# First full version of a fused DLRM tower in raw Bass: table gathers, interaction block and top MLP over five hand-synchronised engine streams

A Trainium2 kernel in raw Bass, reviewed for correctness before it was run.

## The reference

~~~python
import numpy as np
import jax
import jax.numpy as jnp
def _softmax(x, axis=-1):
    return jax.nn.softmax(x, axis=axis)
def _gelu(x):
    return jax.nn.gelu(x, approximate=True)
def _silu(x):
    return jax.nn.silu(x)
def _sigmoid(x):
    return jax.nn.sigmoid(x)
def _layernorm(x, axis=-1, eps=1e-05):
    m = jnp.mean(x, axis=axis, keepdims=True)
    v = jnp.var(x, axis=axis, keepdims=True)
    return (x - m) / jnp.sqrt(v + eps)
def _scatter_add(tgt, idx, src, axis=0):
    return tgt.at[idx].add(src)
def _segment_sum(src, seg, n):
    return jax.ops.segment_sum(src, seg, n)
kernel_name = 'mk_dlrm_tower_d1_rec_r8_cffe1a'
def setup_inputs(seed: int=0):
    np.random.seed(seed)
    _w = jnp.asarray
    def _rec_inputs():
        import jax
        import jax.numpy as jnp
        _tk = jax.random.key(seed)
        ids = jnp.stack([jax.random.randint(jax.random.fold_in(_tk, 200 + f), (2048,), 0, v, jnp.int32) for f, v in enumerate([125000, 125000, 12500, 125000, 1250, 1000, 12500, 1250, 1000, 1000, 1000, 1000, 1250, 1250, 1000, 1250, 12500, 12500, 12500, 1000, 12500, 1000, 1000, 12500, 1000, 12500])], axis=1)
        tbl_0 = 0.05 * jax.random.normal(jax.random.fold_in(_tk, 500 + 0), (125000, 64), jnp.float32)
        tbl_1 = 0.05 * jax.random.normal(jax.random.fold_in(_tk, 500 + 1), (125000, 64), jnp.float32)
        tbl_2 = 0.05 * jax.random.normal(jax.random.fold_in(_tk, 500 + 2), (12500, 64), jnp.float32)
        tbl_3 = 0.05 * jax.random.normal(jax.random.fold_in(_tk, 500 + 3), (125000, 64), jnp.float32)
        tbl_4 = 0.05 * jax.random.normal(jax.random.fold_in(_tk, 500 + 4), (1250, 64), jnp.float32)
        tbl_5 = 0.05 * jax.random.normal(jax.random.fold_in(_tk, 500 + 5), (1000, 64), jnp.float32)
        tbl_6 = 0.05 * jax.random.normal(jax.random.fold_in(_tk, 500 + 6), (12500, 64), jnp.float32)
        tbl_7 = 0.05 * jax.random.normal(jax.random.fold_in(_tk, 500 + 7), (1250, 64), jnp.float32)
        tbl_8 = 0.05 * jax.random.normal(jax.random.fold_in(_tk, 500 + 8), (1000, 64), jnp.float32)
        tbl_9 = 0.05 * jax.random.normal(jax.random.fold_in(_tk, 500 + 9), (1000, 64), jnp.float32)
        tbl_10 = 0.05 * jax.random.normal(jax.random.fold_in(_tk, 500 + 10), (1000, 64), jnp.float32)
        tbl_11 = 0.05 * jax.random.normal(jax.random.fold_in(_tk, 500 + 11), (1000, 64), jnp.float32)
        tbl_12 = 0.05 * jax.random.normal(jax.random.fold_in(_tk, 500 + 12), (1250, 64), jnp.float32)
        tbl_13 = 0.05 * jax.random.normal(jax.random.fold_in(_tk, 500 + 13), (1250, 64), jnp.float32)
        tbl_14 = 0.05 * jax.random.normal(jax.random.fold_in(_tk, 500 + 14), (1000, 64), jnp.float32)
        tbl_15 = 0.05 * jax.random.normal(jax.random.fold_in(_tk, 500 + 15), (1250, 64), jnp.float32)
        tbl_16 = 0.05 * jax.random.normal(jax.random.fold_in(_tk, 500 + 16), (12500, 64), jnp.float32)
        tbl_17 = 0.05 * jax.random.normal(jax.random.fold_in(_tk, 500 + 17), (12500, 64), jnp.float32)
        tbl_18 = 0.05 * jax.random.normal(jax.random.fold_in(_tk, 500 + 18), (12500, 64), jnp.float32)
        tbl_19 = 0.05 * jax.random.normal(jax.random.fold_in(_tk, 500 + 19), (1000, 64), jnp.float32)
        tbl_20 = 0.05 * jax.random.normal(jax.random.fold_in(_tk, 500 + 20), (12500, 64), jnp.float32)
        tbl_21 = 0.05 * jax.random.normal(jax.random.fold_in(_tk, 500 + 21), (1000, 64), jnp.float32)
        tbl_22 = 0.05 * jax.random.normal(jax.random.fold_in(_tk, 500 + 22), (1000, 64), jnp.float32)
        tbl_23 = 0.05 * jax.random.normal(jax.random.fold_in(_tk, 500 + 23), (12500, 64), jnp.float32)
        tbl_24 = 0.05 * jax.random.normal(jax.random.fold_in(_tk, 500 + 24), (1000, 64), jnp.float32)
        tbl_25 = 0.05 * jax.random.normal(jax.random.fold_in(_tk, 500 + 25), (12500, 64), jnp.float32)
        _rk = jax.random.fold_in(_tk, 7)
        r_dense_t = 7.22013e-05 + 1.00017 * jax.random.normal(jax.random.fold_in(_rk, 101), (2048, 256), jnp.float32)
        W_top1 = 0.0360844 * jax.random.normal(jax.random.fold_in(_tk, 801), (768, 512), jnp.float32)
        W_top2 = 0.0441942 * jax.random.normal(jax.random.fold_in(_tk, 802), (512, 256), jnp.float32)
        W_top3 = 0.0625 * jax.random.normal(jax.random.fold_in(_tk, 803), (256, 1), jnp.float32)
        b_top1 = jnp.zeros((512,), jnp.float32)
        b_top2 = jnp.zeros((256,), jnp.float32)
        return (r_dense_t, ids, tbl_0, tbl_1, tbl_2, tbl_3, tbl_4, tbl_5, tbl_6, tbl_7, tbl_8, tbl_9, tbl_10, tbl_11, tbl_12, tbl_13, tbl_14, tbl_15, tbl_16, tbl_17, tbl_18, tbl_19, tbl_20, tbl_21, tbl_22, tbl_23, tbl_24, tbl_25, W_top1, b_top1, W_top2, b_top2, W_top3)
    r_dense_t, ids, tbl_0, tbl_1, tbl_2, tbl_3, tbl_4, tbl_5, tbl_6, tbl_7, tbl_8, tbl_9, tbl_10, tbl_11, tbl_12, tbl_13, tbl_14, tbl_15, tbl_16, tbl_17, tbl_18, tbl_19, tbl_20, tbl_21, tbl_22, tbl_23, tbl_24, tbl_25, W_top1, b_top1, W_top2, b_top2, W_top3 = _rec_inputs()
    def _L0_rec_setup():
        import jax, jax.numpy as jnp
        import numpy as np
        EPS = 1e-05
        NI = 33
        TRIL_I, TRIL_J = np.tril_indices(NI, k=-1)
        def layer_norm(x, g, b):
            m = jnp.mean(x, axis=-1, keepdims=True)
            v = jnp.mean(jnp.square(x - m), axis=-1, keepdims=True)
            return (x - m) * jax.lax.rsqrt(v + EPS) * g + b
        key = jax.random.key(seed)
        ks = jax.random.split(key, 8)
        B, D_DENSE, N_SP, D_SP = (4096, 256, 26, 64)
        E, PROJ, MAXD, NFLAT = (128, 32, 512, 528)
        dense_t = jax.random.normal(ks[0], (B, D_DENSE), dtype=jnp.float32)
        sparse_t = jax.random.normal(ks[1], (B, N_SP, D_SP), dtype=jnp.float32)
        Wd = jax.random.normal(ks[2], (E, D_DENSE), dtype=jnp.float32) / np.sqrt(D_DENSE)
        Ws = jax.random.normal(ks[3], (E, D_SP), dtype=jnp.float32) / np.sqrt(D_SP)
        Wsi = jax.random.normal(ks[4], (PROJ, N_SP), dtype=jnp.float32) / np.sqrt(N_SP)
        Wl = jax.random.normal(ks[5], (MAXD, NFLAT), dtype=jnp.float32) / np.sqrt(NFLAT)
        gd = jnp.ones((E,), jnp.float32)
        bd = jnp.zeros((E,), jnp.float32)
        gs = jnp.ones((E,), jnp.float32)
        bs = jnp.zeros((E,), jnp.float32)
        gsi = jnp.ones((PROJ,), jnp.float32)
        bsi = jnp.zeros((PROJ,), jnp.float32)
        gl = jnp.ones((MAXD,), jnp.float32)
        bl = jnp.zeros((MAXD,), jnp.float32)
        return {'dense_t': dense_t, 'sparse_t': sparse_t, 'Wd': Wd, 'gd': gd, 'bd': bd, 'Ws': Ws, 'gs': gs, 'bs': bs, 'Wsi': Wsi, 'gsi': gsi, 'bsi': bsi, 'Wl': Wl, 'gl': gl, 'bl': bl, 'dims_in_use': 384}
    _L0_rec_all = _L0_rec_setup()
    _L0_rec_in = {k: v for k, v in _L0_rec_all.items() if k in ('Wd', 'gd', 'bd', 'Ws', 'gs', 'bs', 'Wsi', 'gsi', 'bsi', 'Wl', 'gl', 'bl')}
    del _L0_rec_all
    return {'r_dense_t': r_dense_t, 'ids': ids, 'tbl_0': tbl_0, 'tbl_1': tbl_1, 'tbl_2': tbl_2, 'tbl_3': tbl_3, 'tbl_4': tbl_4, 'tbl_5': tbl_5, 'tbl_6': tbl_6, 'tbl_7': tbl_7, 'tbl_8': tbl_8, 'tbl_9': tbl_9, 'tbl_10': tbl_10, 'tbl_11': tbl_11, 'tbl_12': tbl_12, 'tbl_13': tbl_13, 'tbl_14': tbl_14, 'tbl_15': tbl_15, 'tbl_16': tbl_16, 'tbl_17': tbl_17, 'tbl_18': tbl_18, 'tbl_19': tbl_19, 'tbl_20': tbl_20, 'tbl_21': tbl_21, 'tbl_22': tbl_22, 'tbl_23': tbl_23, 'tbl_24': tbl_24, 'tbl_25': tbl_25, 'W_top1': W_top1, 'b_top1': b_top1, 'W_top2': W_top2, 'b_top2': b_top2, 'W_top3': W_top3, 'L0_rec_Wd': _L0_rec_in['Wd'], 'L0_rec_gd': _L0_rec_in['gd'], 'L0_rec_bd': _L0_rec_in['bd'], 'L0_rec_Ws': _L0_rec_in['Ws'], 'L0_rec_gs': _L0_rec_in['gs'], 'L0_rec_bs': _L0_rec_in['bs'], 'L0_rec_Wsi': _L0_rec_in['Wsi'], 'L0_rec_gsi': _L0_rec_in['gsi'], 'L0_rec_bsi': _L0_rec_in['bsi'], 'L0_rec_Wl': _L0_rec_in['Wl'], 'L0_rec_gl': _L0_rec_in['gl'], 'L0_rec_bl': _L0_rec_in['bl']}
def reference(r_dense_t, ids, tbl_0, tbl_1, tbl_2, tbl_3, tbl_4, tbl_5, tbl_6, tbl_7, tbl_8, tbl_9, tbl_10, tbl_11, tbl_12, tbl_13, tbl_14, tbl_15, tbl_16, tbl_17, tbl_18, tbl_19, tbl_20, tbl_21, tbl_22, tbl_23, tbl_24, tbl_25, W_top1, b_top1, W_top2, b_top2, W_top3, L0_rec_Wd, L0_rec_gd, L0_rec_bd, L0_rec_Ws, L0_rec_gs, L0_rec_bs, L0_rec_Wsi, L0_rec_gsi, L0_rec_bsi, L0_rec_Wl, L0_rec_gl, L0_rec_bl):
    import jax
    import jax.numpy as jnp
    def _L0_rec_ref(dense_t, sparse_t, Wd, gd, bd, Ws, gs, bs, Wsi, gsi, bsi, Wl, gl, bl, dims_in_use):
        import jax, jax.numpy as jnp
        import numpy as np
        EPS = 1e-05
        NI = 33
        TRIL_I, TRIL_J = np.tril_indices(NI, k=-1)
        def layer_norm(x, g, b):
            m = jnp.mean(x, axis=-1, keepdims=True)
            v = jnp.mean(jnp.square(x - m), axis=-1, keepdims=True)
            return (x - m) * jax.lax.rsqrt(v + EPS) * g + b
        x = layer_norm(dense_t @ Wd.T, gd, bd)
        y = layer_norm(jnp.einsum('bnd,ed->bne', sparse_t, Ws), gs, bs)
        y = jnp.einsum('bne,pn->bep', y, Wsi)
        y = layer_norm(y, gsi, bsi)
        y = jnp.swapaxes(y, 1, 2)
        T = jnp.concatenate([x[:, None, :], y], axis=1)
        Z = jnp.einsum('bnd,bmd->bnm', T, T)
        Zflat = Z[:, TRIL_I, TRIL_J]
        out = layer_norm(Zflat @ Wl.T, gl, bl)
        maxd = out.shape[-1]
        mask = (jnp.arange(maxd) < dims_in_use).astype(out.dtype)
        return out * mask
    e = jnp.stack([tbl_0[ids[:, 0]], tbl_1[ids[:, 1]], tbl_2[ids[:, 2]], tbl_3[ids[:, 3]], tbl_4[ids[:, 4]], tbl_5[ids[:, 5]], tbl_6[ids[:, 6]], tbl_7[ids[:, 7]], tbl_8[ids[:, 8]], tbl_9[ids[:, 9]], tbl_10[ids[:, 10]], tbl_11[ids[:, 11]], tbl_12[ids[:, 12]], tbl_13[ids[:, 13]], tbl_14[ids[:, 14]], tbl_15[ids[:, 15]], tbl_16[ids[:, 16]], tbl_17[ids[:, 17]], tbl_18[ids[:, 18]], tbl_19[ids[:, 19]], tbl_20[ids[:, 20]], tbl_21[ids[:, 21]], tbl_22[ids[:, 22]], tbl_23[ids[:, 23]], tbl_24[ids[:, 24]], tbl_25[ids[:, 25]]], axis=1)
    z = _L0_rec_ref(r_dense_t, e, L0_rec_Wd, L0_rec_gd, L0_rec_bd, L0_rec_Ws, L0_rec_gs, L0_rec_bs, L0_rec_Wsi, L0_rec_gsi, L0_rec_bsi, L0_rec_Wl, L0_rec_gl, L0_rec_bl, 384)
    z = z.reshape(z.shape[0], -1)
    h = jnp.concatenate([z, r_dense_t], axis=1)
    h = jnp.maximum(h @ W_top1 + b_top1, 0.0)
    h = jnp.maximum(h @ W_top2 + b_top2, 0.0)
    y = h @ W_top3
    return y
_drawn_inputs = setup_inputs
def setup_inputs(seed=0):
    import zlib
    import numpy as np
    out = dict(_drawn_inputs(seed))
    spreads = {'b_top1': (0.0, 0.1),
     'b_top2': (0.0, 0.1),
     'L0_rec_gd': (1.0, 0.6),
     'L0_rec_bd': (0.0, 0.8),
     'L0_rec_gs': (1.0, 0.6),
     'L0_rec_bs': (0.0, 0.1),
     'L0_rec_gsi': (1.0, 0.2),
     'L0_rec_bsi': (0.0, 0.1),
     'L0_rec_gl': (1.0, 0.2),
     'L0_rec_bl': (0.0, 0.1)}
    factors = {}
    for name, (base, spread) in spreads.items():
        noise = np.random.default_rng([zlib.crc32(name.encode()), seed]).standard_normal(out[name].shape)
        drawn = base * np.exp(spread * noise) if base else spread * noise
        out[name] = jnp.asarray(drawn.astype(out[name].dtype))
    for name, factor in factors.items():
        out[name] = (out[name] * factor).astype(out[name].dtype)
    return out
~~~

## The kernel

A first version; none has passed the check yet.

The kernel runs the whole tower in one launch: embedding gathers, three layer norms, feature interaction, the 528-wide layer with its norm, and the three-layer MLP. The means of the `gs` and `gsi` norms are removed by centring the weights (`ws_c` and `wsi_c`). The `gsi`/`bsi` affine terms are folded into `wl_sb` and an extra weight block `w9`, so the interaction matmuls work on plain normalised features. Sixteen tiles of 128 examples flow through eight chunks each, with projection, combination and interaction one chunk apart and the MLP trailing by one or two tiles. The middle twelve tiles run in a per-engine `Fori`; the first two and the tail are unrolled.

~~~python
import concourse.bass as bass
import numpy as np
from concourse import mybir
from contextlib import ExitStack
BATCH = 2048
NF = 26
DSP = 64
E = 128
PROJ = 32
DD = 256
MAXD = 512
USED = 384
H1, H2 = 512, 256
EPS = 1e-5
P = 128
TILE = 128
TILES = BATCH // TILE
GROUP = 4
CHUNK = 4 * GROUP
CHUNKS = TILE // CHUNK
ROWS = GROUP * NF
COLS = PROJ + 2
QB = PROJ // 4
ZK = QB + 1
UK = USED // P
DK = DD // P
PIECES = [(0, 4), (4, 7), (7, 10), (10, 13)]
SLOTS = TILE // 4
MOVES = 4 * 4 + 2 * 4 + 1
_FIELDS = [("ident", P), ("ident_sum", P), ("delta_p", PROJ), ("delta_q", QB * PROJ), ("bsi_p", 1),
           ("bsi_q", QB), ("gsi_p", 1), ("gsi_q", QB), ("gsi_free", PROJ), ("ws", E), ("wsi", P),
           ("gs", E), ("gd", 1), ("bd", 1), ("gl", UK), ("bl", UK), ("b1", H1 // P), ("b2", H2 // P),
           ("w3", H2 // P), ("wd", DK * E)]
FIELD = {}
NPAR = 0
for _name, _width in _FIELDS:
    FIELD[_name] = (NPAR, NPAR + _width)
    NPAR += _width
def build(nc, tables, ids, params, bs_row, dense_t, wl, w1, w2, out):
    fp32 = mybir.dt.float32
    i32 = mybir.dt.int32
    ALU = mybir.AluOpType
    ACT = mybir.ActivationFunctionType
    AX = mybir.AxisListType
    with ExitStack() as ctx:
        def sb(name, shape, dt=fp32):
            return ctx.enter_context(nc.sbuf_tensor(name, shape, dt))
        def bank(name):
            return ctx.enter_context(nc.psum_tensor(name, [P, 512], fp32))
        def sem(name):
            return ctx.enter_context(nc.semaphore(name))
        par = sb("par", [P, NPAR])
        wl_sb = sb("wl_sb", [P, ZK, MAXD])
        w9 = sb("w9", [P, MAXD])
        w1_sb = sb("w1_sb", [P, UK + DK, H1])
        w2_sb = sb("w2_sb", [P, H1 // P, H2])
        dense_sb = sb("dense_sb", [P, DK, BATCH])
        fold = sb("fold", [P, ZK, P])
        ws_c = sb("ws_c", [P, E])
        wsi_c = sb("wsi_c", [P, P])
        gg = sb("gg", [P, QB])
        means = sb("means", [P, 8])
        ones = sb("ones", [P, PROJ])
        eps_sb = sb("eps_sb", [P, 1])
        x_stats = sb("x_stats", [P, TILES, 6])
        x_mv = sb("x_mv", [P, TILES, 2])
        x_sd = sb("x_sd", [P, TILES])
        x_rs = sb("x_rs", [P, TILES])
        x_t = sb("x_t", [P, BATCH])
        x_sum = sb("x_sum", [P, BATCH])
        idx = [sb(f"idx{i}", [P, NF], i32) for i in range(2)]
        emb = [sb(f"emb{i}", [P, NF, DSP]) for i in range(2)]
        emb_t = [sb(f"emb_t{i}", [P, TILE, NF]) for i in range(2)]
        feat = [sb(f"feat{i}", [P, TILE, COLS]) for i in range(2)]
        sq_y = [sb(f"sq_y{i}", [P, 512]) for i in range(2)]
        ss_y = [sb(f"ss_y{i}", [P, 4]) for i in range(2)]
        sd_y = [sb(f"sd_y{i}", [P, 4]) for i in range(2)]
        rs_y = [sb(f"rs_y{i}", [P, 4]) for i in range(2)]
        y_sb = [sb(f"y_sb{i}", [P, 4, E]) for i in range(2)]
        sq_u = [sb(f"sq_u{i}", [P, 512]) for i in range(2)]
        ss_u = [sb(f"ss_u{i}", [P, CHUNK]) for i in range(2)]
        sd_u = [sb(f"sd_u{i}", [P, CHUNK]) for i in range(2)]
        rs_u = [sb(f"rs_u{i}", [P, CHUNK]) for i in range(2)]
        z_stage = [sb(f"z_stage{i}", [P, 4, SLOTS, QB]) for i in range(2)]
        z_extra = [sb(f"z_extra{i}", [P, 2, SLOTS]) for i in range(2)]
        z_k = [sb(f"z_k{i}", [P, 4, SLOTS, QB]) for i in range(2)]
        z_9 = [sb(f"z_9{i}", [P, 4, SLOTS]) for i in range(2)]
        zn = sb("zn", [P, USED])
        l_stats = sb("l_stats", [P, 6])
        l_mv = sb("l_mv", [P, 2])
        l_sd = sb("l_sd", [P, 1])
        l_rs = sb("l_rs", [P, 1])
        zn_t = sb("zn_t", [P, UK, TILE])
        h1_t = sb("h1_t", [P, H1 // P, TILE])
        h2_t = sb("h2_t", [P, H2 // P, TILE])
        out_sb = sb("out_sb", [1, BATCH])
        xn = feat[0][:, :, :].rearrange("p a b -> p (a b)")[:, 0:BATCH].rearrange("p (t e) -> p t e", t=TILES)
        p_y = [bank(f"p_y{i}") for i in range(2)]
        p_u = [bank(f"p_u{i}") for i in range(2)]
        p_z = [bank(f"p_z{i}") for i in range(2)]
        p_t = bank("p_t")
        p_o = bank("p_o")
        def F(name, lo=0, hi=P):
            a, b = FIELD[name]
            return par[lo:hi, a:b]
        s_par = sem("s_par")
        s_dense = sem("s_dense")
        s_wl = sem("s_wl")
        s_w12 = sem("s_w12")
        s_bsrow = sem("s_bsrow")
        s_idx = [sem(f"s_idx{i}") for i in range(2)]
        s_gather = [sem(f"s_gather{i}") for i in range(2)]
        s_clear = sem("s_clear")
        s_xmm = sem("s_xmm")
        s_xstat = sem("s_xstat")
        s_xmv = sem("s_xmv")
        s_xsd = sem("s_xsd")
        s_xrs = sem("s_xrs")
        s_xn = sem("s_xn")
        s_xtr = sem("s_xtr")
        s_xt = sem("s_xt")
        s_xsmm = sem("s_xsmm")
        s_xs = sem("s_xs")
        s_mean = sem("s_mean")
        s_cen = sem("s_cen")
        s_wsimm = sem("s_wsimm")
        s_wsi = sem("s_wsi")
        s_fold = sem("s_fold")
        s_w9mm = sem("s_w9mm")
        s_w9 = sem("s_w9")
        s_gg = sem("s_gg")
        s_wls = sem("s_wls")
        s_y = sem("s_y")
        s_sqy = sem("s_sqy")
        s_ssy = sem("s_ssy")
        s_sdy = sem("s_sdy")
        s_rsy = sem("s_rsy")
        s_ysb = sem("s_ysb")
        s_u = sem("s_u")
        s_squ = sem("s_squ")
        s_ssu = sem("s_ssu")
        s_sdu = sem("s_sdu")
        s_rsu = sem("s_rsu")
        s_feat = sem("s_feat")
        s_z = sem("s_z")
        s_zs = sem("s_zs")
        s_tr = sem("s_tr")
        s_embt = sem("s_embt")
        s_zk = [sem(f"s_zk{i}") for i in range(2)]
        s_l = sem("s_l")
        s_lst = sem("s_lst")
        s_lmv = sem("s_lmv")
        s_lsd = sem("s_lsd")
        s_lrs = sem("s_lrs")
        s_zn = sem("s_zn")
        s_zt = sem("s_zt")
        s_znt = sem("s_znt")
        s_h1 = sem("s_h1")
        s_h1t = sem("s_h1t")
        s_h2 = sem("s_h2")
        s_h2t = sem("s_h2t")
        s_o = sem("s_o")
        s_osb = sem("s_osb")
        s_out = sem("s_out")
        block = ctx.enter_context(nc.Block())
        def need(eng, s, value):
            if not isinstance(value, int) or value > 0:
                eng.wait_ge(s, value)
        def over_tiles(eng, tile):
            for t in (0, 1):
                tile(t, t, 0)
            with eng.Fori(1, TILES // 2 - 1) as i:
                for par_ in range(2):
                    tile(i * 2 + par_, None, i, par_)
            for t in range(TILES - 2, TILES + 2):
                tile(t, t, t // 2)
        @block.sync
        def _(sp):
            sp.dma_start(idx[0][:, :], ids[0:TILE, :]).then_inc(s_idx[0], 16)
            sp.dma_start(par[:, :], params).then_inc(s_par, 16)
            sp.dma_start(idx[1][:, :], ids[TILE:2 * TILE, :]).then_inc(s_idx[1], 16)
            sp.dma_start(dense_sb[:, :, :], dense_t.rearrange("(k p) b -> p k b", p=P)).then_inc(s_dense, 16)
            sp.dma_start(wl_sb[:, :, :], wl).then_inc(s_wl, 16)
            for b in range(2):
                sp.dma_start(y_sb[b][ROWS:ROWS + 1, :, :], bs_row).then_inc(s_bsrow, 16)
            sp.dma_start(w1_sb[:, 0:UK, :],
                         w1[0:USED, :].rearrange("(k p) n -> p k n", p=P)).then_inc(s_w12, 16)
            sp.dma_start(w1_sb[:, UK:UK + DK, :],
                         w1[MAXD:MAXD + DD, :].rearrange("(k p) n -> p k n", p=P)).then_inc(s_w12, 16)
            sp.dma_start(w2_sb[:, :, :], w2.rearrange("(k p) n -> p k n", p=P)).then_inc(s_w12, 16)
            sp.wait_ge(s_xs, 4)
            def tile(t, known, uses, b=None):
                b = known % 2 if b is None else b
                if known is None or known + 2 < TILES:
                    sp.wait_ge(s_gather[b], (uses + 1) * (16 * NF))
                    rows = ids[bass.ds((t + 2) * TILE, TILE), :]
                    sp.dma_start(idx[b][:, :], rows).then_inc(s_idx[b], 16)
                if known is None or 1 <= known <= TILES:
                    o = 1 - b
                    need(sp, s_zs, t * CHUNKS)
                    need(sp, s_l, t - 2)
                    for g in range(4):
                        for j in range(4):
                            sp.dma_start(z_k[o][32 * j:32 * j + 32, g, :, :],
                                         z_stage[o][32 * g:32 * g + 32, j, :, :]).then_inc(s_zk[o], 16)
                        for e in range(2):
                            sp.dma_start(z_9[o][32 * e:32 * e + 32, g, :],
                                         z_extra[o][32 * g:32 * g + 32, e, :]).then_inc(s_zk[o], 16)
                    sums = x_sum[64:96, bass.ds((t - 1) * TILE, TILE)]
                    sp.dma_start(z_9[o][64:96, :, :].rearrange("p g i -> p (g i)"), sums).then_inc(s_zk[o], 16)
            over_tiles(sp, tile)
            sp.wait_ge(s_osb, TILES)
            sp.dma_start(out.rearrange("b a -> a b"), out_sb[:, :]).then_inc(s_out, 16)
            sp.wait_ge(s_out, 16)
        @block.gpsimd
        def _(pool):
            def tile(t, known, uses, b=None):
                if known is not None and known >= TILES:
                    return
                b = known % 2 if b is None else b
                pool.wait_ge(s_idx[b], (uses + 1) * 16)
                need(pool, s_tr, (t - 1) * len(PIECES))
                for n in range(NF):
                    pool.indirect_dma_start(
                        emb[b][:, n, :], None, tables[n],
                        bass.IndirectOffsetOnAxis(ap=idx[b][:, n:n + 1], axis=0)).then_inc(s_gather[b], 16)
            over_tiles(pool, tile)
        @block.tensor
        def _(pe):
            banks = [p_y[0], p_y[1], p_u[0], p_u[1]]
            pe.wait_ge(s_par, 16)
            pe.wait_ge(s_dense, 16)
            wd = F("wd").rearrange("p (k e) -> p k e", k=DK)
            for q in range(4):
                for i in range(4):
                    t = 4 * q + i
                    for k in range(DK):
                        last = pe.matmul(banks[q][:, i * E:i * E + E], dense_sb[:, k, t * TILE:t * TILE + TILE],
                                         wd[:, k, :], start=(k == 0), stop=(k == DK - 1))
                last.then_inc(s_xmm, 1)
            pe.wait_ge(s_cen, 2)
            pe.matmul(p_o[:, 0:P], F("ident_sum", 0, ROWS), wsi_c[0:ROWS, :], start=True, stop=True).then_inc(s_wsimm, 1)
            pe.wait_ge(s_wl, 16)
            pe.wait_ge(s_fold, 6)
            for k in range(ZK):
                last = pe.matmul(p_t[:, :], fold[:, k, :], wl_sb[:, k, :], start=(k == 0), stop=(k == ZK - 1))
            last.then_inc(s_w9mm, 1)
            xbanks = [p_z[0], p_z[1], p_y[0], p_y[1]]
            for q in range(4):
                pe.wait_ge(s_xn, 4 * q + 4 if q < 2 else TILES)
                for i in range(4):
                    last = pe.transpose(xbanks[q][:, i * TILE:i * TILE + TILE], xn[:, 4 * q + i, :], F("ident"))
                last.then_inc(s_xtr, 1)
            pe.wait_ge(s_clear, 1)
            pe.wait_ge(s_wsi, 1)
            for q in range(4):
                pe.wait_ge(s_xt, q + 1)
                if q >= 2:
                    pe.wait_ge(s_xs, q - 1)
                dst = p_u[q % 2]
                pe.matmul(dst[64:96, :], ones[:, :], x_t[:, 512 * q:512 * q + 512],
                          start=True, stop=True).then_inc(s_xsmm, 1)
            def transposes(t, b, k, uses):
                if k == 0:
                    pe.wait_ge(s_gather[b], (uses + 1) * (16 * NF))
                need(pe, s_embt, (t * len(PIECES) + k) * 2)
                a, z = PIECES[k]
                for n in range(a, z):
                    last = pe.transpose(p_t[:, (n - a) * TILE:(n - a + 1) * TILE],
                                        emb[b][:, 2 * n:2 * n + 2, :].rearrange("p n d -> p (n d)"), F("ident"))
                last.then_inc(s_tr, 1)
            pe.wait_ge(s_w9, 1)
            for k in range(len(PIECES)):
                transposes(0, 0, k, 0)
            pe.wait_ge(s_bsrow, 32)
            pe.wait_ge(s_xs, 4)
            pe.wait_ge(s_w12, 48)
            def project(s, c, b):
                for g in range(4):
                    e0 = g * SLOTS + c * GROUP
                    last = pe.matmul(p_y[c % 2][0:ROWS, g * E:g * E + E],
                                     emb_t[b][:, e0:e0 + GROUP, :].rearrange("p a b -> p (a b)"),
                                     ws_c[:, :], start=True, stop=True)
                last.then_inc(s_y, 1)
            def combine(c):
                for g in range(4):
                    last = pe.matmul(p_u[c % 2][:, g * P:g * P + P], y_sb[c % 2][0:ROWS + 1, g, :],
                                     wsi_c[0:ROWS + 1, :], start=True, stop=True)
                last.then_inc(s_u, 1)
            def interact(c, b):
                for e in range(CHUNK):
                    i, g = e // 4, e % 4
                    v = feat[b][:, g * SLOTS + c * GROUP + i, :]
                    last = pe.matmul(p_z[c % 2][32 * g:32 * g + 32, i * COLS:(i + 1) * COLS],
                                     v[:, 0:PROJ], v, start=True, stop=True)
                last.then_inc(s_z, 1)
            def layer(b, ks):
                for k in ks:
                    if k < QB:
                        lhs = z_k[b][:, :, :, k].rearrange("p g i -> p (g i)")
                        rhs = wl_sb[:, k, :]
                    else:
                        lhs = z_9[b][:, :, :].rearrange("p g i -> p (g i)")
                        rhs = w9[:, :]
                    last = pe.matmul(p_o[:, :], lhs, rhs, start=(k == 0), stop=(k == ZK - 1))
                if ks[-1] == ZK - 1:
                    last.then_inc(s_l, 1)
            def tile(t, known, uses, b=None):
                live = known is None or known < TILES
                nxt = known is None or known + 1 < TILES
                prev = known is None or 1 <= known <= TILES
                prev2 = known is None or known >= 2
                b = known % 2 if b is None else b
                o = 1 - b
                for c in range(CHUNKS):
                    s = t * CHUNKS + c
                    if live:
                        if c == 0:
                            need(pe, s_embt, (t + 1) * (2 * len(PIECES)))
                        need(pe, s_ysb, s - 1)
                        project(s, c, b)
                    if live and known != 0 or c == 0 and prev or known == 0 and c >= 1:
                        need(pe, s_ysb, s)
                        need(pe, s_feat, s - 2)
                        combine((c - 1) % CHUNKS)
                    if live and known != 0 or c < 2 and prev or known == 0 and c >= 2:
                        need(pe, s_feat, s - 1)
                        need(pe, s_zs, s - 3)
                        interact((c - 2) % CHUNKS, b if c >= 2 else o)
                    if c == 0 and prev2:
                        pe.wait_ge(s_h1t, (t - 1) * (H1 // P))
                        for m in range(H2 // P):
                            for k in range(H1 // P):
                                last = pe.matmul(p_o[:, m * TILE:(m + 1) * TILE], w2_sb[:, k, m * P:(m + 1) * P],
                                                 h1_t[:, k, :], start=(k == 0), stop=(k == H1 // P - 1))
                        last.then_inc(s_h2, 1)
                    if c == 1 and prev2:
                        pe.wait_ge(s_h2t, t - 1)
                        for k in range(H2 // P):
                            last = pe.matmul(p_o[0:1, 0:TILE], F("w3")[:, k:k + 1], h2_t[:, k, :],
                                             start=(k == 0), stop=(k == H2 // P - 1))
                        last.then_inc(s_o, 1)
                    if c == 3 and prev:
                        if known == 1:
                            pe.wait_ge(s_wls, QB)
                        pe.wait_ge(s_zk[o], ((t - 1 - o) // 2 + 1 if known is not None else uses + (1 - o)) * (16 * MOVES))
                        need(pe, s_osb, t - 1)
                        layer(o, range(0, 5))
                    if c == 4 and prev:
                        layer(o, range(5, ZK))
                    if c >= 4 and nxt:
                        nuses = uses + b
                        transposes(t + 1, o, c - 4, nuses)
                    if c == 6 and prev:
                        pe.wait_ge(s_zn, t)
                        for k in range(UK):
                            last = pe.transpose(p_o[:, k * TILE:(k + 1) * TILE], zn[:, k * P:(k + 1) * P], F("ident"))
                        last.then_inc(s_zt, 1)
                    if c == 7 and prev:
                        pe.wait_ge(s_znt, t * UK)
                        for m in range(H1 // P):
                            for k in range(UK + DK):
                                rhs = zn_t[:, k, :] if k < UK else dense_sb[:, k - UK, bass.ds((t - 1) * TILE, TILE)]
                                last = pe.matmul(p_o[:, m * TILE:(m + 1) * TILE], w1_sb[:, k, m * P:(m + 1) * P],
                                                 rhs, start=(k == 0), stop=(k == UK + DK - 1))
                        last.then_inc(s_h1, 1)
            over_tiles(pe, tile)
        @block.scalar
        def _(act):
            act.wait_ge(s_clear, 1)
            act.wait_ge(s_xmv, TILES)
            act.activation(x_sd[:, :], x_mv[:, :, 1], ACT.Sqrt, bias=eps_sb[:, 0:1]).then_inc(s_xsd, 1)
            xbanks = [p_z[0], p_z[1], p_y[0], p_y[1]]
            for q in range(4):
                act.wait_ge(s_xtr, q + 1)
                act.activation(x_t[:, 512 * q:512 * q + 512], xbanks[q][:, :], ACT.Identity,
                               scale=F("gd"), bias=F("bd")).then_inc(s_xt, 1)
            for q in range(4):
                act.wait_ge(s_xsmm, q + 1)
                act.activation(x_sum[64:96, 512 * q:512 * q + 512], p_u[q % 2][64:96, :],
                               ACT.Copy).then_inc(s_xs, 1)
            def land(t, k, b):
                need(act, s_tr, t * len(PIECES) + k + 1)
                a, z = PIECES[k]
                src = p_t[:, 0:(z - a) * TILE].rearrange("p (n b) -> p n b", n=z - a)
                for h in range(2):
                    dst = emb_t[b][64 * h:64 * h + 64, :, 2 * a + h:2 * z:2].rearrange("p b n -> p n b")
                    act.activation(dst, src[64 * h:64 * h + 64, :, :], ACT.Copy).then_inc(s_embt, 1)
            act.wait_ge(s_clear, 5)
            for k in range(len(PIECES)):
                land(0, k, 0)
            def tile(t, known, uses, b=None):
                live = known is None or known < TILES
                nxt = known is None or known + 1 < TILES
                prev = known is None or 1 <= known <= TILES
                b = known % 2 if b is None else b
                o = 1 - b
                for c in range(CHUNKS):
                    s = t * CHUNKS + c
                    q = c % 2
                    r = (c - 1) % 2
                    u_live = live and known != 0 or c == 0 and prev or known == 0 and c >= 1
                    z_live = live and known != 0 or c < 2 and prev or known == 0 and c >= 2
                    if live:
                        need(act, s_y, s + 1)
                        need(act, s_ssy, s - 1)
                        act.activation(sq_y[q][0:ROWS, :], p_y[q][0:ROWS, :], ACT.Square).then_inc(s_sqy, 1)
                    if u_live:
                        need(act, s_u, s)
                        need(act, s_ssu, s - 2)
                        act.activation(sq_u[r][:, :], p_u[r][:, :], ACT.Square).then_inc(s_squ, 1)
                    if live:
                        need(act, s_ssy, s + 1)
                        need(act, s_rsy, s - 1)
                        act.activation(sd_y[q][0:ROWS, :], ss_y[q][0:ROWS, :], ACT.Sqrt, scale=1.0 / E,
                                       bias=eps_sb[0:ROWS, 0:1]).then_inc(s_sdy, 1)
                    if z_live:
                        zb = b if c >= 2 else o
                        zc = (c - 2) % CHUNKS
                        need(act, s_z, s - 1)
                        if zc == 0:
                            need(act, s_zk[zb], uses * (16 * MOVES))
                        src = p_z[q][:, 0:GROUP * COLS].rearrange("p (i q) -> p i q", i=GROUP)
                        act.activation(
                            z_stage[zb][:, :, zc * GROUP:(zc + 1) * GROUP, :].rearrange("p j i q -> p i j q"),
                            src[:, :, 0:PROJ].rearrange("p i (j q) -> p i j q", j=4), ACT.Copy)
                        act.activation(
                            z_extra[zb][:, :, zc * GROUP:(zc + 1) * GROUP].rearrange("p e i -> p i e"),
                            src[:, :, PROJ:COLS], ACT.Copy).then_inc(s_zs, 1)
                    if u_live:
                        need(act, s_ssu, s)
                        need(act, s_rsu, s - 2)
                        act.activation(sd_u[r][:, :], ss_u[r][:, :], ACT.Sqrt, scale=1.0 / PROJ,
                                       bias=eps_sb[:, 0:1]).then_inc(s_sdu, 1)
                    if c >= 4 and nxt:
                        land(t + 1, c - 4, o)
                    if c == 5 and prev:
                        act.wait_ge(s_lmv, t)
                        act.activation(l_sd[:, :], l_mv[:, 1:2], ACT.Sqrt, bias=eps_sb[:, 0:1]).then_inc(s_lsd, 1)
                    if c == 6 and prev:
                        act.wait_ge(s_zt, t)
                        need(act, s_h1, t - 1)
                        for k in range(UK):
                            act.activation(zn_t[:, k, :], p_o[:, k * TILE:(k + 1) * TILE], ACT.Identity,
                                           scale=F("gl")[:, k:k + 1], bias=F("bl")[:, k:k + 1]).then_inc(s_znt, 1)
                    if c == 7 and prev:
                        act.wait_ge(s_h1, t)
                        need(act, s_h2, t - 1)
                        for m in range(H1 // P):
                            act.activation(h1_t[:, m, :], p_o[:, m * TILE:(m + 1) * TILE], ACT.Relu,
                                           bias=F("b1")[:, m:m + 1]).then_inc(s_h1t, 1)
            over_tiles(act, tile)
        @block.vector
        def _(v):
            v.memset(ones[:, :], 1.0)
            v.memset(eps_sb[:, :], EPS).then_inc(s_clear, 1)
            v.wait_ge(s_par, 16)
            v.tensor_reduce(means[:, 0:1], F("ws"), AX.X, ALU.add).then_inc(s_mean, 1)
            wsi3 = F("wsi").rearrange("p (g q) -> p g q", g=GROUP)
            v.tensor_reduce(means[:, 2:6], wsi3, AX.X, ALU.add).then_inc(s_mean, 1)
            v.wait_ge(s_mean, 2)
            v.tensor_scalar(means[:, 0:1], means[:, 0:1], 1.0 / E, None, ALU.mult).then_inc(s_mean, 1)
            v.tensor_scalar(means[:, 2:6], means[:, 2:6], 1.0 / PROJ, None, ALU.mult).then_inc(s_mean, 1)
            v.wait_ge(s_mean, 4)
            v.tensor_scalar(ws_c[:, :], F("ws"), means[:, 0:1], None, ALU.subtract).then_inc(s_cen, 1)
            v.tensor_tensor(wsi_c[:, :].rearrange("p (g q) -> p g q", g=GROUP), wsi3,
                            means[:, 2:6].unsqueeze(2).to_broadcast([P, GROUP, PROJ]), ALU.subtract).then_inc(s_cen, 1)
            v.memset(fold[:, :, :], 0.0).then_inc(s_fold, 1)
            v.wait_ge(s_fold, 1)
            S = fold[:, 0:QB, 32:64]
            v.tensor_tensor(S, F("delta_p").unsqueeze(1).to_broadcast([P, QB, PROJ]),
                            F("bsi_q").unsqueeze(2).to_broadcast([P, QB, PROJ]), ALU.mult).then_inc(s_fold, 1)
            v.tensor_scalar(fold[:, 0:QB, 96], F("bsi_q"), F("bsi_p"), float(E), ALU.mult, ALU.mult)
            v.tensor_scalar(fold[:, QB, 0:32], F("delta_p"), F("gsi_p"), None, ALU.mult)
            v.tensor_copy(fold[:, QB, 64:65], F("bsi_p")).then_inc(s_fold, 1)
            v.wait_ge(s_fold, 3)
            v.scalar_tensor_tensor(S, F("delta_q").rearrange("p (k q) -> p k q", k=QB), F("bsi_p"), S,
                                   ALU.mult, ALU.add).then_inc(s_fold, 1)
            v.wait_ge(s_fold, 4)
            v.tensor_tensor(S, S, F("gsi_free").unsqueeze(1).to_broadcast([P, QB, PROJ]), ALU.mult).then_inc(s_fold, 1)
            v.tensor_scalar(gg[:, :], F("gsi_q"), F("gsi_p"), None, ALU.mult).then_inc(s_fold, 1)
            banks = [p_y[0], p_y[1], p_u[0], p_u[1]]
            for t in range(TILES):
                if t % 4 == 0:
                    v.wait_ge(s_xmm, t // 4 + 1)
                v.bn_stats(x_stats[:, t, :], banks[t // 4][:, t % 4 * E:t % 4 * E + E]).then_inc(s_xstat, 1)
            for t in range(TILES):
                v.wait_ge(s_xstat, t + 1)
                v.bn_aggr(x_mv[:, t, :], x_stats[:, t, :]).then_inc(s_xmv, 1)
            v.wait_ge(s_xsd, 1)
            v.reciprocal(x_rs[:, :], x_sd[:, :]).then_inc(s_xrs, 1)
            v.wait_ge(s_xrs, 1)
            for t in range(TILES):
                v.tensor_scalar(xn[:, t, :], banks[t // 4][:, t % 4 * E:t % 4 * E + E], x_mv[:, t, 0:1],
                                x_rs[:, t:t + 1], ALU.subtract, ALU.mult).then_inc(s_xn, 1)
            for b in range(2):
                v.memset(emb_t[b][:, :, :], 0.0).then_inc(s_clear, 1)
                v.memset(z_9[b][:, :, :], 1.0).then_inc(s_clear, 1)
            v.wait_ge(s_wsimm, 1)
            v.wait_ge(s_cen, 2)
            v.tensor_copy(wsi_c[:, :], p_o[:, 0:P]).then_inc(s_wsi, 1)
            v.wait_ge(s_w9mm, 1)
            v.tensor_copy(w9[:, :], p_t[:, :]).then_inc(s_w9, 1)
            for k in range(QB):
                v.tensor_scalar(wl_sb[:, k, :], wl_sb[:, k, :], gg[:, k:k + 1], None, ALU.mult).then_inc(s_wls, 1)
            v.wait_ge(s_xtr, 4)
            for b in range(2):
                v.memset(feat[b][:, :, PROJ + 1], 1.0)
            def tile(t, known, uses, b=None):
                live = known is None or known < TILES
                prev = known is None or 1 <= known <= TILES
                prev2 = known is None or known >= 2
                b = known % 2 if b is None else b
                o = 1 - b
                for c in range(CHUNKS):
                    s = t * CHUNKS + c
                    q = c % 2
                    r = (c - 1) % 2
                    u_live = live and known != 0 or c == 0 and prev or known == 0 and c >= 1
                    if live:
                        need(v, s_sqy, s + 1)
                        v.tensor_reduce(ss_y[q][0:ROWS, :],
                                        sq_y[q][0:ROWS, :].rearrange("p (g e) -> p g e", g=4),
                                        AX.X, ALU.add).then_inc(s_ssy, 1)
                    if c == 5 and prev:
                        v.wait_ge(s_l, t)
                        v.bn_stats(l_stats[:, :], p_o[:, :]).then_inc(s_lst, 1)
                    if u_live:
                        need(v, s_squ, s)
                        v.tensor_reduce(ss_u[r][:, :], sq_u[r][:, :].rearrange("p (b q) -> p b q", b=CHUNK),
                                        AX.X, ALU.add).then_inc(s_ssu, 1)
                    if c == 5 and prev:
                        v.wait_ge(s_lst, t)
                        v.bn_aggr(l_mv[:, :], l_stats[:, :]).then_inc(s_lmv, 1)
                    if live:
                        need(v, s_sdy, s + 1)
                        v.reciprocal(rs_y[q][0:ROWS, :], sd_y[q][0:ROWS, :]).then_inc(s_rsy, 1)
                        need(v, s_rsy, s + 1)
                        need(v, s_u, s - 1)
                        for g in range(4):
                            last = v.scalar_tensor_tensor(
                                y_sb[q][0:ROWS, g, :], p_y[q][0:ROWS, g * E:g * E + E], rs_y[q][0:ROWS, g:g + 1],
                                F("gs", 0, ROWS), ALU.mult, ALU.mult)
                        last.then_inc(s_ysb, 1)
                    if u_live:
                        fc = (c - 1) % CHUNKS
                        fb = b if c >= 1 else o
                        need(v, s_sdu, s)
                        v.reciprocal(rs_u[r][:, :], sd_u[r][:, :]).then_inc(s_rsu, 1)
                        if fc == 0:
                            need(v, s_z, (t - 1) * CHUNKS)
                            if known == 0:
                                v.wait_ge(s_xt, 4)
                            v.tensor_copy(feat[fb][:, :, PROJ], x_t[:, bass.ds(t * TILE, TILE)])
                        need(v, s_rsu, s)
                        dst = feat[fb][:, :, 0:PROJ].rearrange("p (g c i) q -> p g c i q", g=4, i=GROUP)
                        v.tensor_tensor(dst[:, :, fc, :, :],
                                        p_u[r][:, :].rearrange("p (g i q) -> p g i q", g=4, i=GROUP),
                                        rs_u[r][:, :].rearrange("p (g i) -> p g i", g=4).unsqueeze(3)
                                        .to_broadcast([P, 4, GROUP, PROJ]), ALU.mult).then_inc(s_feat, 1)
                    if c == 5 and prev:
                        v.wait_ge(s_lsd, t)
                        v.reciprocal(l_rs[:, :], l_sd[:, :]).then_inc(s_lrs, 1)
                        v.wait_ge(s_lrs, t)
                        v.tensor_scalar(zn[:, :], p_o[:, 0:USED], l_mv[:, 0:1], l_rs[:, 0:1],
                                        ALU.subtract, ALU.mult).then_inc(s_zn, 1)
                    if c == 0 and prev2:
                        v.wait_ge(s_h2, t - 1)
                        for m in range(H2 // P):
                            last = v.tensor_scalar(h2_t[:, m, :], p_o[:, m * TILE:(m + 1) * TILE],
                                                   F("b2")[:, m:m + 1], 0.0, ALU.add, ALU.max)
                        last.then_inc(s_h2t, 1)
                    if c == 1 and prev2:
                        v.wait_ge(s_o, t - 1)
                        v.tensor_copy(out_sb[0:1, bass.ds((t - 2) * TILE, TILE)], p_o[0:1, 0:TILE]).then_inc(s_osb, 1)
            over_tiles(v, tile)
def kernel(**inputs):
    import concourse.bacc as _bacc
    from concourse.bass_utils import run_bass_kernel_spmd as _run
    a = {name: np.ascontiguousarray(value) for name, value in inputs.items()}
    f32 = np.float32
    tri = {(i, j): i * (i - 1) // 2 + j for i in range(PROJ + 1) for j in range(i)}
    wlT = a["L0_rec_Wl"].T
    wl = np.zeros((P, ZK, MAXD), f32)
    for p in range(PROJ):
        wl[p, QB] = wlT[tri[p + 1, 0]]
        for q in range(p):
            wl[PROJ * (q // QB) + p, q % QB] = wlT[tri[p + 1, q + 1]]
    prm = np.zeros((P, NPAR), f32)
    def put(name, value, rows=slice(None)):
        lo, hi = FIELD[name]
        prm[rows, lo:hi] = value
    put("ident", np.eye(P, dtype=f32))
    isum = np.zeros((P, P), f32)
    isum[:ROWS, :ROWS] = np.eye(ROWS, dtype=f32)
    isum[:ROWS, ROWS] = 1.0
    put("ident_sum", isum)
    put("delta_p", np.tile(np.eye(PROJ, dtype=f32), (4, 1)))
    dq = np.zeros((P, QB, PROJ), f32)
    bq = np.zeros((P, QB), f32)
    gq = np.zeros((P, QB), f32)
    gsi, bsi = a["L0_rec_gsi"], a["L0_rec_bsi"]
    for j in range(4):
        for k in range(QB):
            dq[PROJ * j:PROJ * j + PROJ, k, QB * j + k] = 1.0
            bq[PROJ * j:PROJ * j + PROJ, k] = bsi[QB * j + k]
            gq[PROJ * j:PROJ * j + PROJ, k] = gsi[QB * j + k]
    put("delta_q", dq.reshape(P, QB * PROJ))
    put("bsi_q", bq)
    put("gsi_q", gq)
    put("bsi_p", np.tile(bsi, 4)[:, None])
    put("gsi_p", np.tile(gsi, 4)[:, None])
    put("gsi_free", np.tile(gsi, (P, 1)))
    put("ws", np.concatenate([a["L0_rec_Ws"].T, a["L0_rec_Ws"].T]))
    wsi = np.zeros((P, P), f32)
    for g in range(GROUP):
        wsi[NF * g:NF * g + NF, PROJ * g:PROJ * g + PROJ] = a["L0_rec_Wsi"].T
    put("wsi", wsi)
    put("gs", np.tile(a["L0_rec_gs"], (P, 1)))
    put("gd", a["L0_rec_gd"][:, None])
    put("bd", a["L0_rec_bd"][:, None])
    put("gl", a["L0_rec_gl"][:USED].reshape(UK, P).T)
    put("bl", a["L0_rec_bl"][:USED].reshape(UK, P).T)
    put("b1", a["b_top1"].reshape(H1 // P, P).T)
    put("b2", a["b_top2"].reshape(H2 // P, P).T)
    put("w3", a["W_top3"].reshape(H2 // P, P).T)
    put("wd", a["L0_rec_Wd"].T.reshape(DK, P, E).transpose(1, 0, 2).reshape(P, DK * E))
    nc = _bacc.Bacc("TRN2", target_bir_lowering=False, num_devices=1)
    arrays = {f"tbl_{n}_dram": a[f"tbl_{n}"] for n in range(NF)}
    arrays.update(
        ids_dram=a["ids"], params_dram=prm,
        bs_dram=np.tile(a["L0_rec_bs"], (1, 4)).reshape(1, 4, E),
        dense_dram=np.ascontiguousarray(a["r_dense_t"].T), wl_dram=wl,
        w1_dram=a["W_top1"], w2_dram=a["W_top2"])
    ap = {k: nc.dram_tensor(k, x.shape, mybir.dt.from_np(x.dtype), kind="ExternalInput").ap()
          for k, x in arrays.items()}
    out = nc.dram_tensor("out_dram", (BATCH, 1), mybir.dt.float32, kind="ExternalOutput").ap()
    build(nc, [ap[f"tbl_{n}_dram"] for n in range(NF)], ap["ids_dram"], ap["params_dram"], ap["bs_dram"],
          ap["dense_dram"], ap["wl_dram"], ap["w1_dram"], ap["w2_dram"], out)
    r = _run(nc, [arrays], core_ids=[0])
    return r.results[0]["out_dram"]
~~~

## The check

The check is the build for the chip, then a run in the instruction-level simulator with its race detector on. The run must end, and the outputs must be finite and agree with the reference within bounds. The ways it can end:

A. it passes
B. a data race: two accesses to the same memory (SBUF, PSUM or DRAM) that nothing orders, a PSUM bank conflict among them
C. a semaphore race: a wait that different increments can meet, or an increment or clear that is not ordered with a wait and can change what the wait sees
D. deadlock or hang: instructions wait on each other for ever, whether the build finds the cycle, the simulator stops, or the run times out
E. NaN or inf turns up in an output or on the way
F. wrong values: finite, but they differ from the reference by more than the check allows
G. a read of memory that was never written or still holds another tile's data, or an access out of bounds
H. the build refuses the kernel: no space, an operand or instruction that the hardware rules do not allow, or a check of the builder such as low-precision accumulation
I. the chip stops the program with an error

## The review, before the run

**PSUM bank `p_o` (most shared).** For tile t the order is h2 (c=0), o (c=1), layer (c=3 and 4), bn_stats and `zn` (c=5), transposes (c=6), h1 (c=7).
- Each PE overwrite waits for the last reader: `s_h1t >= (t-1)*4`, `s_h2t >= t-1`, `s_osb >= t-1`, `s_zn >= t`, `s_znt >= t*UK`.
- At t=16, `s_osb` must reach 15, and the vector engine supplies that at t=16, c=1. At t=17 the count reaches 16, which the final store needs.
- The layer's accumulation is split over two chunks, but nothing else touches `p_o` between them.

**`p_y`, `p_u`, `p_z`, `p_t`.**
- `project(s)` waits `s_ysb >= s-1`, which is chunk s-2 in the same bank.
- `combine` of chunk s-1 waits `s_feat >= s-2`, which frees chunk s-3.
- `interact` of chunk s-2 waits `s_zs >= s-3`, which frees chunk s-4.
- Scalar and vector reads of one bank are chained through `s_sqy`/`s_ssy`/`s_sdy` and the `_u` twins.
- The single `p_t` bank alternates by `s_tr` and `s_embt`; each piece gives one and two increments, and the waits `(t*4+k)*2` match.
- In the prologue, `p_y` is reused for transposes only after `s_xn >= TILES`. The x-sum reuse of `p_u` waits `s_xs >= q-1`.

**DMA semaphores.**
- Moves per tile: 16 + 8 + 1 = 25 = `MOVES`. Every wait on `s_zk` is a whole multiple of 400.
- The layer's count is `uses + (1 - o)` in the loop. For t=2i it gives i, and for t=2i+1 it gives i+1. The unrolled form gives 7, 8, 8 for t=14, 15, 16. All are right.
- `s_gather` waits cover all 26 gathers. Same-parity gathers cannot restart until `idx[b]` is reloaded, which follows the full count. No partial count can satisfy a wait.

**Buffer reuse.**
- `emb[b]`: `s_tr >= (t-1)*4` covers tile t-2.
- `emb_t[o]`: scalar has already passed `s_y >= t*8+1`.
- `z_stage`: the `s_zk` wait at `zc == 0`. `z_k` and `z_9`: `s_l >= t-2`.
- `feat`: `s_z >= (t-1)*8` before its first chunk. The `xn` alias in `feat[0]` is overwritten only after `s_xtr >= 4`.
- Same-engine read-after-write has its own waits (`s_rsy`, `s_rsu`, `s_lst`, `s_lrs`, `s_fold`, `s_mean`).

**Deadlock.** Every wait points to an earlier slot, or to an earlier step of the same slot. At c=5, vector's bn_aggr precedes scalar's `l_sd`, and scalar's `sd_y`/`sd_u` precede it too, so there is no cycle. SP's moves need `s_zs >= t*8`, reached at c=1, before PE waits at c=3.

**Uninitialised reads.** `y_sb` row 104 comes from `bs_row`. `emb_t` is zeroed before landing. `z_9` rows 96–127 stay 1.0, and `w9` rows 97–127 are zero. The 136 columns of `p_z` are all written in four quadrants.

**Numerics.** `wl` placement matches `tri[p+1, q+1]`. The fold gives gsi_r·(δ_pr·bsi_q + δ_qr·bsi_p), E·bsi_p·bsi_q, gsi_p and bsi_p in rows 32–63, 96, 0–31 and 64. `ident_sum` supplies Σ_n wsi for `bs`. Variances are biased with eps inside the root. All of it is fp32.

**Space.** SBUF totals about 199,100 bytes per partition, against roughly 208 KiB usable by the Trainium skill's SBUF page. PSUM uses exactly eight banks. There are about 62 semaphores.

**Hardware shapes.** No access pattern needs more than three free dimensions. Compute operands start at partitions 0, 32, 64 or 96, and only a DMA starts at 104. One vector instruction never takes two PSUM tensors.

**Least trust.** The builder surface: the M=32 matmul output `p_z[c % 2][32 * g:32 * g + 32, ...]` at partition 96, the stepped slice `2 * a + h:2 * z:2`, whose odd length must round up, and register-valued waits and `bass.ds` slices inside `Fori`. The Trainium skill's TensorE page allows column tile 96. The other two cannot be closed from the code alone.

Chances: A 0.56, B 0.09, C 0.03, D 0.05, E 0.01, F 0.07, G 0.03, H 0.15, I 0.01.

Forecast: A.

## The result

The version passed the check.

## Why

The pass fits a reading in which each shared place has a wait set at the right count. The passing run is the only evidence, and no run leaves a wait out, so each slip below is not run.

**`p_o`, five uses per tile.** At tile t the PE waits `s_h1t` at (t-1)*4, `s_h2t` at t-1, `s_osb` at t-1, `s_zn` at t and `s_znt` at t*3, each the count left by the previous reader. Tile 17 runs the h2 and output steps and lifts `s_osb` to the 16 that SP awaits. Had the unrolled tail stopped at tile 16, that wait would never be met.

**Accumulation groups sharing a bank.** The Trainium skill's PSUM page says an opening matmul clears the written-bits of the whole bank in the quadrants it touches. In the h1 and h2 code, `m` is the outer loop and `k` the inner, so one group closes before the next `start=(k == 0)`. With the loops swapped, a later start would make the earlier group's next matmul overwrite its partial sum. The layer's group is split between chunks 3 and 4, and no other code writes `p_o` between those two calls.

**`wl_sb` scaled in place.** `w9` must be built from the unscaled weights. Vector waits `v.wait_ge(s_w9mm, 1)` before multiplying by `gg`, and the PE waits `pe.wait_ge(s_wls, QB)` before the first layer. Without the first wait, `w9` could be copied from `p_t` before its matmuls had finished, and `wl_sb` could be scaled while they still read it.

That wait also covers `gg`. Vector never waits for `s_fold` at 6, but the PE does before the `w9` matmuls, so `s_w9mm` implies that `gg` was written. `wsi_c` is overwritten in the same way, after `s_wsimm`.

**Move counts.** Each tile issues 16 + 8 + 1 = 25 moves on one parity of `s_zk`, which is 400. The loop's `uses + (1 - o)` gives i at t=2i and i+1 at t=2i+1; the unrolled formula gives 1 at t=1 and 7, 8, 8 at t=14, 15, 16. A second tile of one parity cannot add to the count early. SP needs `s_zs` at t*8, and Scalar first waits `uses * (16 * MOVES)` at `zc == 0`. A value one tile too low would let the layer read `z_k` before its moves land.

**The `xn` alias of `feat[0]`.** Its readers are the x transposes. Vector waits `v.wait_ge(s_xtr, 4)` before writing the ones column. Placing that memset beside the first two, of `ones` and `eps_sb`, would let later `xn` writes destroy ones in `feat[0]`.

**`emb_t` halves.** Even features fill partitions 0–63 and odd ones 64–127, while `ws` is stacked twice. The opposite halves stay zero because `land` never writes them, and Scalar waits `act.wait_ge(s_clear, 5)` first. Stale data there would be added to every projection.

**`z_9` padding.** Rows 96–127 keep the memset 1.0. Row 96 carries the constant term, and `w9` rows 97–127 are zero because those `fold` columns are zero.

The pass does not show how much numerical margin the check left, nor which waits could be removed without failure.

## On a chip

A simulator pass does not show that a chip keeps the orders which rest on one engine finishing its instructions in sequence, such as the first `z_stage` activation, which carries no increment of its own and is covered by the `s_zs` of the next. It also leaves open the chip's `Sqrt` accuracy, for which the Trainium skill's ScalarE page advises measuring. The first point rests on the code, and no chip run is shown.

## The review in hindsight

The forecast was right. The step that decided it was working the counts out with numbers: `s_osb` reaching 15 and then 16, 25 moves matching `MOVES`, and the layer's wait giving i, i+1 and 7, 8, 8. Following each bank to its last reader, not just its last writer, closed most of the race risk.

One line was too broad: "Same-engine read-after-write has its own waits", with `s_fold` in the list. `gg` is written with the sixth `s_fold` increment, and Vector never waits for six. One path of the order runs through the PE, from `pe.wait_ge(s_fold, 6)` to `v.wait_ge(s_w9mm, 1)`. `x_mv` is similar: Vector's read of it for `xn` is ordered through Scalar's wait on `s_xmv` and its increment of `s_xsd`.

The review also passed over the order of in-place scaling against the building of `w9`, and did not say why several accumulation groups may share one bank. Both hold, but each deserved a line. By Python's slice rule the stepped slice it left open, `2 * a + h:2 * z:2`, has z-a elements for h=0 and for h=1; the code alone does not show that the builder rounds the same way, but the pass fits it.

## What to carry to other kernels

In a hand-synchronised kernel with a rolled loop and unrolled ends, compute each wait's value for the first trips, a general trip and the last ones, and compare it with the increments issued by then. When a buffer is changed in place or aliased, list the readers of the old contents and find the wait that follows the last of them, including waits that reach it through another engine. Where several accumulation groups share a PSUM bank, check that each closes before the next opens with `start=True` in the same quadrants, because on trn2 such an opening matmul clears the written-bits of the whole bank there.
